# Reordered start-up of the causal attention layer: prologue steps of batches 0 and 1, one-off weight preparation, and the first row maxima

A Trainium2 kernel in Tile, reviewed for correctness before it was run.

## The reference

~~~python
import numpy as np
import jax
import jax.numpy as jnp
def _softmax(x, axis=-1):
    return jax.nn.softmax(x, axis=axis)
def _gelu(x):
    return jax.nn.gelu(x, approximate=True)
def _silu(x):
    return jax.nn.silu(x)
def _sigmoid(x):
    return jax.nn.sigmoid(x)
def _layernorm(x, axis=-1, eps=1e-05):
    m = jnp.mean(x, axis=axis, keepdims=True)
    v = jnp.var(x, axis=axis, keepdims=True)
    return (x - m) / jnp.sqrt(v + eps)
def _scatter_add(tgt, idx, src, axis=0):
    return tgt.at[idx].add(src)
def _segment_sum(src, seg, n):
    return jax.ops.segment_sum(src, seg, n)
kernel_name = 'mk_seq_preln_d2_jaxref_r8_8dbafa'
def setup_inputs(seed: int=0):
    np.random.seed(seed)
    _w = jnp.asarray
    def _L0_attn_setup():
        import jax, jax.numpy as jnp
        import numpy as np
        N_EMBD = 128
        N_HEAD = 16
        SEQ = 256
        BATCH = 2
        NEG = -1000000000.0
        key = jax.random.key(seed)
        k0, k1, k2 = jax.random.split(key, 3)
        return {'hidden_states': jax.random.normal(k0, (BATCH, SEQ, N_EMBD), dtype=jnp.float32), 'w_attn': jax.random.normal(k1, (3 * N_EMBD, N_EMBD), dtype=jnp.float32) * 0.02, 'b_attn': jnp.zeros((3 * N_EMBD,), dtype=jnp.float32), 'w_proj': jax.random.normal(k2, (N_EMBD, N_EMBD), dtype=jnp.float32) * 0.02, 'b_proj': jnp.zeros((N_EMBD,), dtype=jnp.float32)}
    _L0_attn_in = _L0_attn_setup()
    def _L0_ffn_setup():
        import jax, jax.numpy as jnp
        import numpy as np
        D_MODEL = 128
        D_FF = 512
        NUM_EXPERTS = 8
        TOP_K = 2
        key = jax.random.key(seed)
        ks = jax.random.split(key, 8)
        s_in = 1.0 / np.sqrt(D_MODEL)
        s_ff = 1.0 / np.sqrt(D_FF)
        x = jax.random.normal(ks[0], (2, 256, D_MODEL), dtype=jnp.float32)
        Wg = jax.random.uniform(ks[1], (D_MODEL, NUM_EXPERTS), minval=-s_in, maxval=s_in, dtype=jnp.float32)
        bg = jax.random.uniform(ks[2], (NUM_EXPERTS,), minval=-s_in, maxval=s_in, dtype=jnp.float32)
        W1 = jax.random.uniform(ks[3], (NUM_EXPERTS, D_MODEL, D_FF), minval=-s_in, maxval=s_in, dtype=jnp.float32)
        b1 = jax.random.uniform(ks[4], (NUM_EXPERTS, D_FF), minval=-s_in, maxval=s_in, dtype=jnp.float32)
        W2 = jax.random.uniform(ks[5], (NUM_EXPERTS, D_FF, D_MODEL), minval=-s_ff, maxval=s_ff, dtype=jnp.float32)
        b2 = jax.random.uniform(ks[6], (NUM_EXPERTS, D_MODEL), minval=-s_ff, maxval=s_ff, dtype=jnp.float32)
        return {'x': x, 'Wg': Wg, 'bg': bg, 'W1': W1, 'b1': b1, 'W2': W2, 'b2': b2}
    _L0_ffn_in = _L0_ffn_setup()
    def _L1_attn_setup():
        import jax, jax.numpy as jnp
        import numpy as np
        B, T, E, H = (2, 256, 128, 16)
        HD = E // H
        def _xavier(key, shape):
            limit = float(np.sqrt(6.0 / (shape[0] + shape[1])))
            return jax.random.uniform(key, shape, dtype=jnp.float32, minval=-limit, maxval=limit)
        key = jax.random.key(seed)
        kx, kq, kk, kv = jax.random.split(key, 4)
        return {'x': jax.random.normal(kx, (B, T, E), dtype=jnp.float32), 'w_Q': _xavier(kq, (E, E)), 'w_K': _xavier(kk, (E, E)), 'w_V': _xavier(kv, (E, E))}
    _L1_attn_in = _L1_attn_setup()
    def _L1_ffn_setup():
        import jax, jax.numpy as jnp
        import numpy as np
        BLOCK = 16
        _GRID = jnp.array([0.0, 0.5, 1.0, 1.5, 2.0, 3.0, 4.0, 6.0], dtype=jnp.float32)
        _MID = jnp.array([0.25, 0.75, 1.25, 1.75, 2.5, 3.5, 5.0], dtype=jnp.float32)
        def fp4_quant_dequant(x):
            shape = x.shape
            xb = x.reshape(shape[:-1] + (shape[-1] // BLOCK, BLOCK))
            scale = jnp.max(jnp.abs(xb), axis=-1, keepdims=True) / 6.0
            scale = jnp.maximum(scale, jnp.float32(1e-12))
            xn = xb / scale
            idx = jnp.searchsorted(_MID, jnp.abs(xn))
            q = _GRID[idx] * jnp.sign(xn) * scale
            return q.reshape(shape)
        def fp4_linear(x, w):
            xq = fp4_quant_dequant(x)
            wq = fp4_quant_dequant(w)
            return jnp.einsum('bsk,nk->bsn', xq, wq)
        key = jax.random.key(seed)
        k1, k2, k3, k4 = jax.random.split(key, 4)
        H, I = (128, 352)
        x = jax.random.normal(k1, (4, 512, H), dtype=jnp.float32)
        w_gate = jax.random.normal(k2, (I, H), dtype=jnp.float32) * 0.02
        w_up = jax.random.normal(k3, (I, H), dtype=jnp.float32) * 0.02
        w_down = jax.random.normal(k4, (H, I), dtype=jnp.float32) * 0.02
        return {'x': x, 'w_gate': w_gate, 'w_up': w_up, 'w_down': w_down}
    _L1_ffn_in = _L1_ffn_setup()
    _d = {'L0_attn_hidden_states': _L0_attn_in['hidden_states'], 'L0_attn_w_attn': _L0_attn_in['w_attn'], 'L0_attn_b_attn': _L0_attn_in['b_attn'], 'L0_attn_w_proj': _L0_attn_in['w_proj'], 'L0_attn_b_proj': _L0_attn_in['b_proj'], 'L0_ffn_Wg': _L0_ffn_in['Wg'], 'L0_ffn_bg': _L0_ffn_in['bg'], 'L0_ffn_W1': _L0_ffn_in['W1'], 'L0_ffn_b1': _L0_ffn_in['b1'], 'L0_ffn_W2': _L0_ffn_in['W2'], 'L0_ffn_b2': _L0_ffn_in['b2'], 'L1_attn_w_Q': _L1_attn_in['w_Q'], 'L1_attn_w_K': _L1_attn_in['w_K'], 'L1_attn_w_V': _L1_attn_in['w_V'], 'L1_ffn_w_gate': _L1_ffn_in['w_gate'], 'L1_ffn_w_up': _L1_ffn_in['w_up'], 'L1_ffn_w_down': _L1_ffn_in['w_down']}
    _x0 = _d['L0_attn_hidden_states']
    _d['L0_attn_hidden_states'] = jax.random.normal(jax.random.fold_in(jax.random.key(seed), 1), (16, 512, 128), dtype=_x0.dtype)
    del _x0
    return _d
def reference(L0_attn_hidden_states, L0_attn_w_attn, L0_attn_b_attn, L0_attn_w_proj, L0_attn_b_proj, L0_ffn_Wg, L0_ffn_bg, L0_ffn_W1, L0_ffn_b1, L0_ffn_W2, L0_ffn_b2, L1_attn_w_Q, L1_attn_w_K, L1_attn_w_V, L1_ffn_w_gate, L1_ffn_w_up, L1_ffn_w_down):
    def _L0_attn_ref(hidden_states, w_attn, b_attn, w_proj, b_proj):
        import jax, jax.numpy as jnp
        import numpy as np
        N_EMBD = 128
        N_HEAD = 16
        SEQ = 256
        BATCH = 2
        NEG = -1000000000.0
        B, S, E = hidden_states.shape
        H = N_HEAD
        D = E // H
        qkv = hidden_states @ w_attn.T + b_attn
        q, k, v = jnp.split(qkv, 3, axis=-1)
        split = lambda t: t.reshape(B, S, H, D).transpose(0, 2, 1, 3)
        q, k, v = (split(q), split(k), split(v))
        w = jnp.einsum('bhnd,bhmd->bhnm', q, k) * jax.lax.rsqrt(float(D))
        mask = jnp.tril(jnp.ones((S, S), dtype=jnp.float32))
        w = jnp.where(mask > 0, w, NEG)
        w = jax.nn.softmax(w, axis=-1)
        attn = jnp.einsum('bhnm,bhmd->bhnd', w, v)
        attn = attn.transpose(0, 2, 1, 3).reshape(B, S, E)
        return attn @ w_proj.T + b_proj
    def _L0_ffn_ref(x, Wg, bg, W1, b1, W2, b2):
        import jax, jax.numpy as jnp
        import numpy as np
        D_MODEL = 128
        D_FF = 512
        NUM_EXPERTS = 8
        TOP_K = 2
        gate_logits = jnp.einsum('bsd,de->bse', x, Wg) + bg
        gate_probs = jax.nn.softmax(gate_logits, axis=-1)
        topk_probs, topk_idx = jax.lax.top_k(gate_probs, TOP_K)
        topk_probs = topk_probs / jnp.sum(topk_probs, axis=-1, keepdims=True)
        onehot = jax.nn.one_hot(topk_idx, NUM_EXPERTS, dtype=x.dtype)
        weights = jnp.einsum('bske,bsk->bse', onehot, topk_probs)
        h = jnp.einsum('bsd,edf->bsef', x, W1) + b1
        h = jax.nn.gelu(h, approximate=False)
        y = jnp.einsum('bsef,efd->bsed', h, W2) + b2
        return jnp.einsum('bsed,bse->bsd', y, weights)
    def _L1_attn_ref(x, w_Q, w_K, w_V):
        import jax, jax.numpy as jnp
        import numpy as np
        B, T, E, H = (2, 256, 128, 16)
        HD = E // H
        def _xavier(key, shape):
            limit = float(np.sqrt(6.0 / (shape[0] + shape[1])))
            return jax.random.uniform(key, shape, dtype=jnp.float32, minval=-limit, maxval=limit)
        Bs, Ts, Es = x.shape
        q = (x @ w_Q).reshape(Bs, Ts, H, HD).transpose(0, 2, 1, 3)
        k = (x @ w_K).reshape(Bs, Ts, H, HD).transpose(0, 2, 1, 3)
        v = (x @ w_V).reshape(Bs, Ts, H, HD).transpose(0, 2, 1, 3)
        scores = jnp.einsum('bhtd,bhsd->bhts', q, k) / jnp.sqrt(jnp.asarray(HD, x.dtype))
        probs = jax.nn.softmax(scores, axis=-1)
        attn = jnp.einsum('bhts,bhsd->bhtd', probs, v)
        return attn.transpose(0, 2, 1, 3).reshape(Bs, Ts, H * HD)
    def _L1_ffn_ref(x, w_gate, w_up, w_down):
        import jax, jax.numpy as jnp
        import numpy as np
        BLOCK = 16
        _GRID = jnp.array([0.0, 0.5, 1.0, 1.5, 2.0, 3.0, 4.0, 6.0], dtype=jnp.float32)
        _MID = jnp.array([0.25, 0.75, 1.25, 1.75, 2.5, 3.5, 5.0], dtype=jnp.float32)
        def fp4_quant_dequant(x):
            shape = x.shape
            xb = x.reshape(shape[:-1] + (shape[-1] // BLOCK, BLOCK))
            scale = jnp.max(jnp.abs(xb), axis=-1, keepdims=True) / 6.0
            scale = jnp.maximum(scale, jnp.float32(1e-12))
            xn = xb / scale
            idx = jnp.searchsorted(_MID, jnp.abs(xn))
            q = _GRID[idx] * jnp.sign(xn) * scale
            return q.reshape(shape)
        def fp4_linear(x, w):
            xq = fp4_quant_dequant(x)
            wq = fp4_quant_dequant(w)
            return jnp.einsum('bsk,nk->bsn', xq, wq)
        gate = fp4_linear(x, w_gate)
        y = fp4_linear(x, w_up)
        h = jax.nn.silu(gate) * y
        return fp4_linear(h, w_down)
    x = L0_attn_hidden_states
    x = x + _L0_attn_ref(_layernorm(x, axis=-1), L0_attn_w_attn, L0_attn_b_attn, L0_attn_w_proj, L0_attn_b_proj)
    x = x + _L0_ffn_ref(_layernorm(x, axis=-1), L0_ffn_Wg, L0_ffn_bg, L0_ffn_W1, L0_ffn_b1, L0_ffn_W2, L0_ffn_b2)
    x = x + _L1_attn_ref(_layernorm(x, axis=-1), L1_attn_w_Q, L1_attn_w_K, L1_attn_w_V)
    x = x + _L1_ffn_ref(_layernorm(x, axis=-1), L1_ffn_w_gate, L1_ffn_w_up, L1_ffn_w_down)
    return x
_drawn_inputs = setup_inputs
def setup_inputs(seed=0):
    import zlib
    import numpy as np
    out = dict(_drawn_inputs(seed))
    spreads = {'L0_attn_b_attn': (0.0, 0.1), 'L0_attn_b_proj': (0.0, 0.1)}
    factors = {'L0_attn_w_attn': 6.105,
     'L0_ffn_b1': 3.876,
     'L0_ffn_b2': 2.779,
     'L1_ffn_w_gate': 5.917,
     'L1_ffn_w_up': 5.798,
     'L1_ffn_w_down': 5.827}
    for name, (base, spread) in spreads.items():
        noise = np.random.default_rng([zlib.crc32(name.encode()), seed]).standard_normal(out[name].shape)
        drawn = base * np.exp(spread * noise) if base else spread * noise
        out[name] = jnp.asarray(drawn.astype(out[name].dtype))
    for name, factor in factors.items():
        out[name] = (out[name] * factor).astype(out[name].dtype)
    return out
~~~

## The kernel before

This version passed the check below.

Parts that the change does not touch are left out, as marked.

~~~python
import math
from contextlib import ExitStack
import concourse.bass as bass
import concourse.tile as tile
from concourse import mybir
from concourse._compat import with_exitstack
F32 = mybir.dt.float32
BF16 = mybir.dt.bfloat16
I32 = mybir.dt.int32
F32R = mybir.dt.float32r
AF = mybir.ActivationFunctionType
ALU = mybir.AluOpType
AX = mybir.AxisListType
PSUM = bass.MemoryType.PSUM
P = 128
H = 16
D = 8
NI = 4
NS = 4
BLOCK = 16
EPS = 1e-5
MASKED = -float(2**30)
C_ID, C_MQ, C_MK, C_HM, C_ONE, C_REV, C_END = 0, 128, 256, 384, 388, 392, 400
# ... lines 24 to 49 left out
):
    nc = tc.nc
    B, S, E = x_in.shape
    NC = S // P
    NE, _, DFF = w1.shape
    NF = DFF // P
    TS = 512
    CAP = B * S + TS
    NT = 2 * B * S // TS + NE - 1
    ROW = E + 3
    I = w_gate.shape[0]
    SCALE = float(D) ** -0.5
    cp = ctx.enter_context(tc.tile_pool(name="const", bufs=1))
    cst = cp.tile([P, C_END], F32, name="cst")
# ... lines 64 to 66 left out
    xs = [cp.tile([P, NC, E], F32, name=f"x{b}") for b in range(B)]
    def fetch(b):
        return nc.sync.dma_start(out=xs[b], in_=x_in[b].rearrange("(c p) e -> p c e", p=P))
    fetch(0)
    wqkv_sb = cp.tile([E, 3 * E], F32, name="wqkv_sb")
    nc.scalar.dma_start(out=wqkv_sb, in_=wqkv)
    bqk_sb = cp.tile([E, 2], F32, name="bqk_sb")
    nc.scalar.dma_start(out=bqk_sb, in_=bqk)
    bv_sb = cp.tile([E, 1], F32, name="bv_sb")
    nc.scalar.dma_start(out=bv_sb, in_=bv.rearrange("o e -> e o"))
    wproj_sb = cp.tile([E, E], F32, name="wproj_sb")
    nc.scalar.dma_start(out=wproj_sb, in_=wproj)
    bproj_sb = cp.tile([1, E], F32, name="bproj_sb")
    nc.scalar.dma_start(out=bproj_sb, in_=bproj)
    wg_sb = cp.tile([E, NE], F32, name="wg_sb")
    nc.gpsimd.dma_start(out=wg_sb, in_=wg)
    bg_bc = cp.tile([P, 1, NE], F32, name="bg_bc")
    nc.gpsimd.dma_start(out=bg_bc[:, 0, :], in_=bg.partition_broadcast(P))
    w1q_sb = cp.tile([E, 3 * E], F32, name="w1q_sb")
    for j, w in enumerate((wq1, wk1, wv1)):
        nc.gpsimd.dma_start(out=w1q_sb[:, j * E : (j + 1) * E], in_=w)
    IC = 4
    IP = I // IC
    cuts = [(i, min(P, I - i)) for i in range(0, I, P)]
    wgT = cp.tile([E, I], F32, name="wgT")
    wuT = cp.tile([E, I], F32, name="wuT")
    wdT = cp.tile([P, len(cuts), E], F32, name="wdT")
    ident_bf = cp.tile([P, P], BF16, name="ident_bf")
    nc.vector.tensor_copy(ident_bf, ident)
    mask_bf = cp.tile([P, 2, P], BF16, name="mask_bf")
# ... lines 97 to 99 left out
    mhalf = cp.tile([P, NC], F32, name="mhalf")
    nc.gpsimd.memset(mhalf, -0.5)
    ones = cp.tile([1, P], F32, name="ones")
    nc.gpsimd.memset(ones, 1.0)
    route = ctx.enter_context(tc.tile_pool(name="route", bufs=1, space=bass.MemoryType.DRAM))
    x_rows = route.tile([NE * CAP + TS, ROW], F32, name="x_rows")
    y_rows = route.tile([NT * TS, E], F32, name="y_rows")
    slots = cp.tile([P, B, 2, NC], I32, name="slots")
    backs = cp.tile([P, B, 2, NC], I32, name="backs")
    tri = cp.tile([P, 3, P], BF16, name="tri")
# ... lines 110 to 113 left out
    first = cp.tile([P, NE], F32, name="first")
# ... lines 115 to 117 left out
    free = cp.tile([P, NE], F32, name="free")
    nc.vector.tensor_copy(free, first)
    last = {}
    def in_order(ins, queue="pe", passing=False):
        if queue in last:
            tc.add_manual_dep(
# ... lines 124 to 146 left out
    def layernorm_steps(pool, b, xn=None):
        xb = xs[b]
        st = {}
        def stats():
            t = pool.tile([P, NC, 6], F32, tag="ln_st", name="ln_st")
# ... lines 152 to 154 left out
        def moments():
            mv = pool.tile([P, NC, 2], F32, tag="ln_mv", name="ln_mv")
            for c in range(NC):
                vec.bn_aggr(mv[:, c, :], st["t"][:, c, :])
            ve = pool.tile([P, NC], F32, tag="ln_ve", name="ln_ve")
            vec.tensor_scalar(ve, mv[:, :, 1], EPS, None, ALU.add)
            rstd = pool.tile([P, NC], F32, tag="ln_rstd", name="ln_rstd")
            in_order(nc.gpsimd.tensor_tensor(rstd, ve, mhalf, ALU.pow), queue="pool")
            st["mv"], st["rstd"], st["ve"] = mv, rstd, ve
        def spread_of(tag):
            std = pool.tile([P, NC], F32, tag=tag, name=tag)
            in_order(nc.gpsimd.tensor_tensor(std, st["ve"], st["rstd"], ALU.mult), queue="pool")
            st["std"] = std
        def negate():
            nm = pool.tile([P, NC], F32, tag="ln_nm", name="ln_nm")
            vec.tensor_scalar(nm, st["mv"][:, :, 0], -1.0, None, ALU.mult)
            st["nm"] = nm
        def apply_all():
            to = pool.tile([P, NC, E], F32, tag="xn", name="xn")
# ... lines 174 to 179 left out
        def shift():
            nm = pool.tile([P, NC], F32, tag="ln_nm", name="ln_nm")
# ... lines 182 to 185 left out
        def apply(part):
            if part == 0:
                st["to"] = (
                    pool.tile([P, NC, E], F32, tag="xn", name="xn") if xn is None else xn()
# ... lines 190 to 201 left out
    def layernorm(pool, b, xn=None, by_act=False, by=None, turns=False):
        xb = xs[b]
        st = pool.tile([P, NC, 6], F32, tag="ln_st", name="ln_st")
        mv = pool.tile([P, NC, 2], F32, tag="ln_mv", name="ln_mv")
# ... lines 206 to 211 left out
        ve = pool.tile([P, NC], F32, tag="ln_ve", name="ln_ve")
        nc.vector.tensor_scalar(ve, mv[:, :, 1], EPS, None, ALU.add)
        rstd = pool.tile([P, NC], F32, tag="ln_rstd", name="ln_rstd")
        in_order(nc.gpsimd.tensor_tensor(rstd, ve, mhalf, ALU.pow), queue="pool")
        nm = pool.tile([P, NC], F32, tag="ln_nm", name="ln_nm")
        nc.vector.tensor_scalar(nm, mv[:, :, 0], -1.0, None, ALU.mult)
        if xn is None:
            xn = pool.tile([P, NC, E], F32, tag="xn", name="xn")
# ... lines 220 to 243 left out
    def transposed(pool, psum, src, tag, copy):
# ... lines 245 to 247 left out
        dst = pool.tile([P, S], F32, tag=tag, name=tag)
        copy(dst, ps)
        return dst
    def table(name, shape, dtype=F32):
        return cp.tile(shape, dtype, name=name)
# ... lines 253 to 256 left out
    NK = B * S // TS
# ... lines 258 to 282 left out
    def plan_tiles(pool):
        past = pool.tile([P, NT, NK], BF16, name="past", bufs=1)
        has = pool.tile([P, 2, NT, NE], BF16, name="has", bufs=1)
# ... lines 286 to 321 left out
        mine = pool.tile(wide, F32, name="mine", tag="pt", bufs=12)
# ... lines 323 to 333 left out
    def clear(e):
        in_order(nc.sync.dma_start(
            out=rows_of(x_rows, slice(e * CAP, e * CAP + TS)),
            in_=zeros.to_broadcast([P, TS // P, ROW]),
        ), queue="sp", passing=True)
    MAGIC, STEP = 1.5 * 2.0**22, 2.0**22 - 4
    def gate_steps(pool, for_dve, b0, NG, bias_gate):
        M = NG * NC
        st = {}
        def small(tag, n=NE, dtype=F32):
            t = pool.tile([P, 2 * NC, n], dtype, tag=tag, name=tag, bufs=1)
# ... lines 345 to 348 left out
        def rows_tile(u):
            st[u] = pool.tile([P, NC, ROW], F32, tag="xg", name="xg", bufs=3)
# ... lines 351 to 446 left out
    def fp4_steps(pool, b):
# ... lines 448 to 455 left out
        def largest():
            st["mx"] = pool.tile([P, S // BLOCK, 1], F32, tag="q_mx", name="q_mx")
# ... lines 458 to 462 left out
        def inverse():
            rc = pool.tile([P, S // BLOCK, 1], F32, tag="q_rc", name="q_rc")
# ... lines 465 to 472 left out
        def size():
            st["a"] = pool.tile([P, NC, E], F32, tag="q_a", name="q_a", bufs=1)
# ... lines 475 to 488 left out
    SM, SM_STEP = 4, 32
    def attention(layer):
# ... lines 491 to 499 left out
        front = actx.enter_context(tc.tile_pool(name=f"attn{layer}", bufs=2))
        pool = front
        keep = actx.enter_context(tc.tile_pool(name=f"keep{layer}", bufs=1))
        dram = actx.enter_context(
            tc.tile_pool(name=f"dram{layer}", bufs=2, space=bass.MemoryType.DRAM)
        )
        ps_s = actx.enter_context(tc.tile_pool(name=f"ps_s{layer}", bufs=2, space=PSUM))
        ring = {}
        def own_ring():
            ps_c = actx.enter_context(tc.tile_pool(name=f"ps_c{layer}", bufs=4, space=PSUM))
            ring["act"] = lambda name: ps_c.tile([P, S], F32, tag="c", name=name)
        if causal:
            own_ring()
        NP = 8
        NHF = 4
        NQK = 4
        def for_dve(name):
            return ps_s.tile([P, 2, S], F32, tag="s", name=name)
        def for_act(name):
            return ring["act"](name)
        wp = keep.tile([E, 2, E], F32, name="wp")
# ... lines 521 to 526 left out
        if causal:
            bp = keep.tile([E, 2], F32, name="bp")
# ... lines 529 to 533 left out
            bv_bc = keep.tile([E, P], F32, name="bv_bc")
            b_bc = keep.tile([P, 1, E], F32, name="b_bc")
            EG = E + NE
            wv = keep.tile([E, EG], F32, name="wv")
            wo = keep.tile([E, EG], F32, name="wo")
            bias_gate = keep.tile([P, 1, NE], F32, name="bias_gate")
            def turned_square(src, name):
                ps = for_dve("ps_w")[:, 0, 0:P]
                turn_to(ps, src)
                t = front.tile([P, S], F32, tag="av_sb", name=name)[:, 0:P]
                vec.tensor_copy(t, ps)
                return t
            def gate_weights():
                mean = front.tile([P, S], F32, tag="av_sb", name="mean")[:, 0:P]
# ... lines 548 to 551 left out
                vec.tensor_copy(wv[:, 0:E], w_sb[:, 2 * E : 3 * E])
            def projection_weights():
                vec.tensor_copy(bv_bc, bv_sb.to_broadcast([E, P]))
                ps = for_dve("ps_b")[:, 0, 0:P]
# ... lines 556 to 566 left out
        pat = keep.tile([P, 1], F32, name="pat")
# ... lines 568 to 570 left out
        zrow = dram.tile([4, 1, NC, P], F32, name="zrow", tag="zrow", bufs=1)
# ... lines 572 to 575 left out
        def strips(n, by_pool=False):
            q = keep.tile([P, NHF, S], F32R, name=f"q{n}")
            in_order(nc.gpsimd.memset(q.bitcast(F32), 0.0), queue="pool")
            k = keep.tile([P, NHF, S], F32R, name=f"k{n}")
# ... lines 580 to 586 left out
        def value_columns(n):
            va = keep.tile([P, NC, H, 32], F32, name=f"va{n}")
# ... lines 589 to 591 left out
        NV = 3 if causal else 2
# ... lines 593 to 595 left out
        def prologue(b):
# ... lines 597 to 601 left out
            def split(t):
# ... lines 603 to 609 left out
                hi = front.tile([P, S], F32R, tag="hi", name=f"hi{t}")
                lo = front.tile([P, S], F32R, tag="lo", name=f"lo{t}")
# ... lines 612 to 614 left out
                full = front.tile([P, S], F32, tag="full", name=f"full{t}", bufs=1)
# ... lines 616 to 622 left out
            def high(t):
                ps, hi, lo = st["split", t]
                act.activation(hi, ps, AF.Identity, bias=bp[:, t : t + 1])
            def low(t):
                ps, hi, lo = st["split", t]
                vec.scalar_tensor_tensor(
# ... lines 629 to 631 left out
            def parted(t):
                parts = []
                for u, part in enumerate(st["split", t][1:]):
                    d = dram.tile([P, S], F32, tag=f"d{t}{u}", name=f"d{t}{u}")
# ... lines 636 to 638 left out
            def spread(hf, only=None):
# ... lines 640 to 649 left out
                if b < 2 and causal:
                    in_order(ins, queue="sp")
                if only == 1:
                    return
                nc.sync.dma_start(out=qs[n][SM::SM_STEP].bitcast(F32), in_=zrow.rearrange("l o c p -> l o (c p)").to_broadcast([4, NHF, S]))
                mx = front.tile([P, NC, 2, NHF], F32, tag="mx", name="mx", bufs=3)
                halves[b, hf] = dict(q=qs[n], k=ks[n], mx=mx)
            def values():
# ... lines 658 to 679 left out
                raw = front.tile([P, NC, NE], F32, tag="raw", name="raw", bufs=4)
# ... lines 681 to 687 left out
            if causal:
# ... lines 689 to 693 left out
                def turn_it():
                    st["xn"] = ln["to"]
                    turn()
                def biased():
                    in_order(nc.gpsimd.tensor_tensor(
                        xs[b], xs[b], b_bc.to_broadcast([P, NC, E]), ALU.add
# ... lines 700 to 703 left out
                return dict(
                    stats=steps["stats"], moments=moments, apply=steps["apply_all"],
                    first_moments=first_moments, apply0=steps["apply0"], apply1=steps["apply1"],
                    spread=lambda: steps["spread_of"]("ln_sd"), turn=turn_it, biased=biased,
                    both=lambda: (split(0), split(1), high(0), high(1)),
                    low=lambda: (low(0), low(1)),
                    first=lambda: spread(0), values=values, second=lambda: spread(1),
                )
            steps, ln = layernorm_steps(front, b)
# ... lines 713 to 718 left out
            return dict(
                norm=norm, turn=turn, turn_of=turn_of, q=lambda: split(0), k=lambda: split(1),
                first=lambda: spread(0), values=values, second=lambda: spread(1),
                first_q=lambda: spread(0, 0), first_k=lambda: spread(0, 1),
                second_q=lambda: spread(1, 0), second_k=lambda: spread(1, 1),
                stats=steps["stats"], moments=moments_of, apply=steps["apply_all"],
            )
# ... lines 726 to 742 left out
            if causal:
                for j in range(2):
                    mm(s4[:, j, :, n - P : n], ident_bf, mask_bf[:, 0:m, :], start=False)
            in_order(
                nc.vector.tensor_reduce(hv["mx"][:, c, :, p0 : p0 + m], s4, AX.X, ALU.max),
                queue="dve",
            )
        def part_max(b, hf):
            hv = halves[b, hf]
            ml = front.tile([P, NC, 2, 2, NHF], F32R, tag="ml", name="ml")
            vec.tensor_copy(ml[:, :, :, 0, :], hv["mx"])
            vec.tensor_tensor(
                ml[:, :, :, 1, :], hv["mx"], ml[:, :, :, 0, :].bitcast(F32), ALU.subtract
            )
            hv["ml"] = ml
        def put_max(b, hf):
            hv = halves[b, hf]
            ml = hv.pop("ml")
            ps = for_act("ps_mx")
            flat = ml.rearrange("p c j l n -> p c (j l n)").bitcast(F32)
            R = 4 * NHF
            for c in range(NC):
                turn_to(ps[0:R, c * P : (c + 1) * P], flat[:, c, :])
            mT = front.tile([R, S], F32R, tag="mT", name="mT")
            act.copy(mT, ps[0:R, :])
            for p in range(NHF):
                nc.sync.dma_start(
                    out=hv["q"][SM::SM_STEP, p, :].bitcast(F32), in_=mT[p::NHF, :].bitcast(F32)
                )
        def main_parts(b, g):
            hv = halves[b, g // 2]
            va = state[b]["va"]
            pts = {}
            acc = {}
            def score(kc, pairs):
                q0 = kc * P if causal else 0
                n = S - q0
                m = len(pairs)
                tiles = [for_act("ps_sc") for j in range(2)]
                for u, i in enumerate(pairs):
                    p = 2 * (g % 2) + i
                    for j, ps in enumerate(tiles):
                        r = strip(j)
                        mm(
                            ps[:, u * n : (u + 1) * n],
                            hv["k"][r, p, kc * P : (kc + 1) * P], hv["q"][r, p, q0:S],
                        )
                for j, ps in enumerate(tiles):
                    pt = pool.tile([P, S], F32, tag="pt", name="pt", bufs=12 if causal else 8)
                    act.activation(pt[:, 0 : m * n], ps[:, 0 : m * n], AF.Exp, scale=SCALE)
                    if causal:
                        head = pt[:, 0 : m * n].rearrange("p (u n) -> p u n", u=m)[:, :, 0:P]
                        in_order(
                            nc.gpsimd.affine_select(
                                head, head, pattern=[[0, m], [1, P]], base=0,
                                channel_multiplier=-1, compare_op=ALU.is_ge, fill=0.0,
                            ),
                            queue="pool",
                        )
                    for u, i in enumerate(pairs):
                        pts[kc, i, j] = pt[:, u * n : (u + 1) * n]
            def attend(kc):
                if kc == 0:
                    acc[0] = for_act("ps_av")
                av = acc[0]
                q0 = kc * P if causal else 0
                for i in range(2):
                    for j in range(2):
                        s = 2 * j + i
                        mm(
                            av[32 * s : 32 * (s + 1), q0:S],
                            va[:, kc, NP * j + 2 * g + i, :],
                            pts.pop((kc, i, j)),
                            start=kc == 0, stop=kc == NC - 1,
                        )
            def leave():
                t = pool.tile([P, S], F32, tag="av_sb", name="av_sb")
                act.copy(t, acc.pop(0))
                return t
            return score, attend, leave
        def divide(b, g, t):
            st = state[b]
            if g == 0:
                st["at"] = pool.tile([P, NC, E], F32, tag="at", name="at")
            ps = for_dve("ps_d")[:, 0, :]
            for c in range(NC):
                cols = slice(c * P, (c + 1) * P)
                turn_to(ps[:, cols], t[:, cols])
            p3 = ps.rearrange("p (n k) -> p n k", k=32)
            rec = pool.tile([P, NC * 4, 1], F32, tag="rec", name="rec")
            vec.reciprocal(rec, p3[:, :, D : D + 1])
            at = st["at"].rearrange("p c (j n d) -> p (c j) (n d)", j=2, d=D)
            vec.tensor_tensor(
                at[:, :, 2 * D * g : 2 * D * (g + 1)].rearrange("p m (i d) -> p m i d", d=D),
                p3[:, :, 0:D].rearrange("p (m i) d -> p m i d", i=2),
                rec.rearrange("p (m i) o -> p m i o", i=2).to_broadcast([P, NC * 2, 2, D]),
                ALU.mult,
            )
        def turn_back(b):
            if causal:
                state[b]["aT"] = transposed(pool, for_act, state[b]["at"], "aT", act.copy)
        def finish(b):
            at = state[b]["at"]
            xf = xs[b].rearrange("p c e -> p (c e)")
            if causal:
                aT = state[b]["aT"]
                ps = for_dve("ps_o")
                for c in range(NC):
                    mm(ps[:, c // 2, EG * (c % 2) : EG * (c % 2 + 1)],
                       aT[:, c * P : (c + 1) * P], wo)
                p4 = ps[:, :, 0 : 2 * EG].rearrange("p b (c e) -> p b c e", e=EG)
                x4 = xs[b].rearrange("p (b c) e -> p b c e", b=2)
                vec.tensor_tensor(x4, x4, p4[:, :, :, 0:E], ALU.add)
                raw = state[b]["raw"]
                raws[b] = raw
                r4 = raw.rearrange("p (b c) e -> p b c e", b=2)
                vec.tensor_tensor(r4, r4, p4[:, :, :, E:EG], ALU.add)
            else:
                in_order(nc.gpsimd.tensor_tensor(
                    xf, xf, at.rearrange("p c e -> p (c e)"), ALU.add
                ), queue="pool")
            del state[b]
        LEAD = 3
        G = 4
        groups = [(b, g) for b in range(B) for g in range(G)]
        def parts(blocks):
            return [(0, 1)] if causal and 2 * blocks * P <= S else [(0,), (1,)]
        def max_steps(n):
            if n >= len(groups):
                return []
            b, g = groups[n]
            return [
                [(lambda c=c, u=u: row_max(b, g, c, u)) for u in parts(c + 1)]
                for c in reversed(range(NC))
            ]
        def max_done(n, step=None):
            if n < len(groups) and n % 2 == 1:
                at = groups[n][0], (n % G) // 2
                if step is None:
                    part_max(*at)
                    put_max(*at)
                else:
                    soon.setdefault(step, []).append(lambda: part_max(*at))
                    later.setdefault(step + (not causal), []).append(lambda: put_max(*at))
        soon, later, last_of = {}, {}, {}
        pro = {}
        if causal:
            pro = {b: prologue(b) for b in range(3)}
            def run(b, *names):
                for name in names:
                    pro[b][name]()
            run(0, "stats", "first_moments")
            fetch(1)
            weights_turned()
            run(0, "apply0", "apply1", "turn", "both")
            pattern()
            strips(0)
            run(1, "stats", "first_moments")
            run(0, "low", "first")
            strips(1)
            run(1, "apply0", "apply1", "turn", "both")
            value_columns(0)
            gate_weights()
            run(0, "spread", "values", "second")
            run(1, "low")
            strips(2)
            run(1, "first")
            value_columns(1)
            run(1, "spread", "values")
            strips(3)
            run(1, "second")
            projection_weights()
            run(0, "biased")
            run(1, "biased")
            in_order(fetch(2), queue="sp")
            for b in range(3, B):
                at = max(NC * G * (b - 2) - 20, 0)
                later.setdefault(at, []).append(lambda b=b: fetch(b))
            for e in range(NE + 1):
                later.setdefault(6 + 2 * e, []).append(lambda e=e: clear(e))
            for n in range(LEAD):
                for fs in max_steps(n):
                    for f in fs:
                        f()
                if n == 2:
                    value_columns(2)
                    run(2, "stats", "moments")
                max_done(n)
            for b in range(2, B):
                if b not in pro:
                    pro[b] = prologue(b)
                T = NC * G * (b - 2)
                for name, at, when in (
                    ("stats", -13, later), ("moments", -9, later), ("apply", 2, later),
                    ("biased", 3, later), ("turn", 6, later), ("values", 7, later),
                    ("both", 10, last_of), ("low", 11, later), ("first", 13, later),
                    ("second", 16, later),
                ):
                    if T + at >= 0:
                        when.setdefault(T + at, []).append(pro[b][name])
        else:
            for b in range(2, B):
                T = NC * G * (b - 2)
                p = pro[b] = prologue(b)
                for k in range(2):
                    p["gather", k], p["add", k] = collect_steps(front, b, k)
                for name, at in (
                    (("gather", 0), -12), (("gather", 1), -4), (("add", 0), -2), (("add", 1), -1),
                    ("stats", 1), ("moments", 3), ("apply", 5), ("turn_of", 7), ("q", 9),
                    ("k", 10), ("first_q", 12), ("first_k", 14), ("second_q", 16),
                    ("second_k", 18), ("values", 18),
                ):
                    if b > 2 or at > 0:
                        later.setdefault(T + at, []).append(p[name])
            hooks = {}
            def between(i, part, f):
                def run(misc):
                    ring["act"] = misc
                    f()
                hooks.setdefault((i, part), []).append(run)
            def start(b, i):
                p = pro[b] = prologue(b)
                between(i, 2, lambda: collect(front, b))
                between(i + 3, 0, p["norm"])
                for m, f in enumerate(("turn", "q", "k", "first")[: 4 - b]):
                    between(i + 4 + m // 2, 2 * (m % 2), p[f])
            for b in range(B):
                between(2 + 2 * b, 0, lambda b=b: places_back(front, b))
            between(0, 2, weights_turned)
            between(0, 2, pattern)
            for n in range(2):
                between(1 + n, 2, lambda n=n: strips(n))
            between(4, 2, lambda: value_columns(0))
            start(0, NE - 1)
            between(NE + 5, 0, pro[0]["values"])
            between(NE + 5, 2, pro[0]["second"])
            rows = [f for n in range(LEAD) for fs in max_steps(n) for f in fs]
            for m, f in enumerate(rows):
                between(NE + 6 + m // 3, m % 3, f)
            m = 2 * len(rows) // 3
            between(NE + 6 + m // 3, m % 3, lambda: max_done(1))
            start(1, 2 * NE - 1)
            for k in range(2):
                between(3 * NE + 4 + k, 2, pro[2]["gather", k])
                between(3 * NE + 8 + k, 2, pro[2]["add", k])
            moe(hooks)
            strict.update(orders)
            pool = actx.enter_context(tc.tile_pool(name="scores", bufs=2))
            keep = actx.enter_context(tc.tile_pool(name="keep", bufs=1))
            own_ring()
            for step, f in (
                (0, lambda: strips(2, True)), (1, pro[1]["first"]), (2, lambda: strips(3, True)),
                (3, pro[1]["second"]), (3, lambda: value_columns(1)), (6, pro[1]["values"]),
            ):
                later.setdefault(step, []).append(f)
        behind, left = [], []
        gate = {}
        def gate_after(b, step):
            ng = 2 if b < B - 4 else 1
            u = b % ng
            if u == 0:
                gate[0] = gate_steps(pool, for_dve, b, ng, bias_gate)
            f = gate[0]
            norm, ln = f["norm"](u)
            lane = gps if b < B - 2 else vec
            if ng == 2:
                steps = (
                    (1, 1), (2, 1), (3, 1), (4, 1), (9, 1), (10, 1), (9, 1), (10, 1), (11, 1),
                    (12, 1), (13, 1), (14, 0), (16, 1), (18, 1), (20, 1), (21, 1), (21, 1),
                )
            elif b < B - 2:
                steps = (
                    (1, 1), (2, 1), (3, 1), (4, 1), (9, 1), (10, 1), (6, 1), (7, 1), (8, 1),
                    (9, 1), (10, 1), (11, 0), (13, 1), (11, 1), (12, 1), (14, 1),
                )
            else:
                steps = (
                    (1, 1), (1, 1), (3, 1), (3, 1), (3, 2), (3, 2), (3, 2), (4, 1), (4, 1),
                    (4, 2), (5, 1), (6, 0), (5, 2), (6, 1), (6, 1), (5, 2),
                )
            todo = [
                norm["stats"], norm["moments"],
                lambda: f["logits"](u, lane, ln["rstd"], raws.pop(b)),
                norm["shift"], norm["apply0"], norm["apply1"],
            ]
            if u == ng - 1:
                todo += [
                    f["first_of_two"], f["second_of_two"], f["second_placed"], f["both"],
                    f["place"], f["taken"], f["shares"], lambda: f["slot"](1),
                    lambda: f["slot"](2),
                ]
                todo += [lambda v=v: f["fill"](v) for v in range(ng)]
            todo = list(zip(steps, todo))
            if u == ng - 1:
                d = max(steps)[0]
                rows = [(v, k, c) for v in range(ng) for k in range(2) for c in range(NC)]
                for m, r in enumerate(rows):
                    at = d + 1 + m
                    if b == B - 4:
                        at = 22 + m
                    elif b == B - 3:
                        at = 14 + m
                    todo.append(((at, 1), lambda r=r: f["send"](*r)))
                if b == B - 1:
                    todo.append(((d, 2), lambda: plan_tiles(pool)))
            whens = soon, later, last_of
            for (d, w), run in todo:
                whens[w].setdefault(step + d, []).append(run)
        def quantize_after(b, step):
            f = fp4_steps(front, b)
            if b == B - 1:
                return
            if b == B - 2:
                for name, d in zip(f, (2, 3, 4, 5, 5, 6, 7, 8, 9, 9, 10)):
                    later.setdefault(step + d, []).append(f[name])
                return
            for name, d in (
                ("stats", 2), ("moments", 4), ("apply", 5), ("largest", 6), ("scale", 6),
                ("inverse", 10), ("scaled", 11), ("size", 12), ("least", 13), ("down", 13),
                ("grid", 14),
            ):
                later.setdefault(step + d, []).append(f[name])
        maxima = []
        def first_maxima(now):
            for f in soon.pop(now, []):
                f()
            n, kc = divmod(now, NC)
            if kc == 0:
                rows[:] = max_steps(n + LEAD)
            if rows:
                maxima[:] = rows.pop(0)
                maxima.pop(0)()
        rows = []
        first_maxima(0)
        for n, (b, g) in enumerate(groups):
            nxt = n + LEAD
            score, attend, leave = main_parts(b, g)
            max_done(nxt, NC * (n + 1))
            for kc in range(NC):
                now = NC * n + kc
                scores = [lambda u=u: score(kc, u) for u in parts(NC - kc)]
                scores.pop(0)()
                if kc == 2 and left:
                    bb, gg, t = left.pop(0)
                    if not causal:
# ... lines 1088 to 1130 left out
    def quantized(pool, src, parts, n, dst, width=None, bufs=None):
# ... lines 1132 to 1135 left out
        def tmp(tag):
            t = pool.tile([P, width], F32, tag=f"{tag}{width}", name=f"{tag}{n}", bufs=bufs)
            return t[0:parts, 0:n]
        def small(tag):
            t = pool.tile([P, nb, 1], F32, tag=f"{tag}{n}", name=f"{tag}{n}")
# ... lines 1141 to 1157 left out
    def places_back(pool, b):
        NB = NK + 1
        if "back" not in tables:
            t = pool.tile([P, 2, NE, NB], F32, name="tile_at", bufs=1)
# ... lines 1162 to 1172 left out
            number = pool.tile([P, NE, NB], I32, name="number", bufs=1)
            nc.gpsimd.iota(number, pattern=[[NB, NE], [1, NB]], base=0, channel_multiplier=0)
            nf = pool.tile([P, NE, NB], F32, name="nf", bufs=1)
# ... lines 1176 to 1192 left out
        q = pool.tile(few, I32, tag="pb_q", name="pb_q", bufs=1)
        vec.tensor_scalar(q, own, TS.bit_length() - 1, None, ALU.logical_shift_right)
        qf = pool.tile(few, F32, tag="pb_f", name="pb_f", bufs=1)
        vec.tensor_copy(qf, q)
        hit = pool.tile(wide, F32, tag="pb_hit", name="pb_hit", bufs=1)
# ... lines 1198 to 1200 left out
        at = pool.tile(few, F32, tag="pb_at", name="pb_at", bufs=1)
# ... lines 1202 to 1205 left out
    def collect_steps(pool, b, k):
        st = {}
        def gather():
            got = pool.tile([P, NC, E], F32, tag="got", name="got")
# ... lines 1210 to 1225 left out
    def moe(hooks):
        ectx = ExitStack()
        pool = ectx.enter_context(tc.tile_pool(name="moe", bufs=2))
        ps_h = ectx.enter_context(tc.tile_pool(name="ps_h", bufs=2, space=PSUM))
        ps_y = ectx.enter_context(tc.tile_pool(name="ps_y", bufs=1, space=PSUM))
        ps_m = ectx.enter_context(tc.tile_pool(name="ps_me", bufs=1, space=PSUM))
        def misc(name):
            return ps_m.tile([P, S], F32, tag="m", name=name)
        tiles = {}
        def load(i):
# ... lines 1236 to 1239 left out
            xt = pool.tile([P, TS // P, ROW], F32, tag="xt", name="xt", bufs=4)
            nc.sync.dma_start(out=xt, in_=rows_of(x_rows, bass.ds(at, TS)))
            w1t = pool.tile([E, DFF], F32, tag="w1t", name="w1t", bufs=4)
            nc.sync.dma_start(out=w1t, in_=w1[bass.ds(e, 1)].rearrange("o e f -> e (o f)"))
            w2t = pool.tile([P, NF, E], F32, tag="w2t", name="w2t", bufs=4)
# ... lines 1245 to 1247 left out
            b1t = pool.tile([P, NF], F32, tag="b1t", name="b1t", bufs=4)
# ... lines 1249 to 1254 left out
            b2t = pool.tile([P, 1, E], F32, tag="b2t", name="b2t", bufs=4)
# ... lines 1256 to 1259 left out
        def enter(i):
# ... lines 1261 to 1263 left out
            w = pool.tile([P, TS // P, 1], F32, tag="wt", name="wt", bufs=3)
# ... lines 1265 to 1270 left out
        def hidden(i):
            t = tiles[i]
            h = pool.tile([P, NF, TS], F32, tag="h", name="h")
            for f in range(NF):
                ps = ps_h.tile([P, TS], F32, tag="h", name="ps_h")
# ... lines 1276 to 1278 left out
        def project(i):
            t = tiles.pop(i)
            ps = ps_y.tile([P, TS // P, E], F32, tag="y", name="ps_y")
# ... lines 1282 to 1287 left out
            y = pool.tile([P, TS // P, E], F32, tag="yt", name="yt")
# ... lines 1289 to 1294 left out
        def ffn_weights():
            parts_ = {}
            def lead(name, w):
                raw = pool.tile([IP, IC, E], F32, tag="raw_w", name="raw_w", bufs=1)
                nc.sync.dma_start(out=raw, in_=w.rearrange("(c p) e -> p c e", p=IP))
                q = pool.tile([P, IC * E], F32, tag="q_w", name="q_w", bufs=1)
# ... lines 1301 to 1316 left out
            def trail():
                raw = pool.tile([E, I], F32, tag="raw_w", name="raw_d", bufs=1)
                nc.sync.dma_start(out=raw, in_=w_down)
                q = pool.tile([P, IC * E], F32, tag="q_w", name="q_d", bufs=1)[:, 0:I]
# ... lines 1321 to 1358 left out
    def gated_ffn():
        fctx = ExitStack()
        pool = fctx.enter_context(tc.tile_pool(name="ffn", bufs=2))
        ps_g = fctx.enter_context(tc.tile_pool(name="ps_gu", bufs=2, space=PSUM))
        ps_m = fctx.enter_context(tc.tile_pool(name="ps_mf", bufs=3, space=PSUM))
        ps_o = fctx.enter_context(tc.tile_pool(name="ps_of", bufs=1, space=PSUM))
        NB = I // BLOCK
        U = NC // 2
        def misc(name):
            return ps_m.tile([P, S], F32, tag="m", name=name)
# ... lines 1369 to 1375 left out
        def scaled_back(b):
            xq = pool.tile([P, NC, E], F32, tag="xq", name="xq")
# ... lines 1378 to 1384 left out
        def up(b, c):
            if c == 0:
                st[b]["h"] = pool.tile([P, NC, I], F32, tag="hid", name="hid", bufs=4)
            cols = slice(c * P, (c + 1) * P)
            ps = ps_g.tile([P, 2, 512], F32, tag="gu", name="ps_gu")
# ... lines 1390 to 1395 left out
        def largest(b, u):
            if u == 0:
                for name in ("mx", "sc", "rc"):
                    st[b][name] = pool.tile([P, NC, NB], F32, tag=f"f_{name}", name=f"f_{name}")
# ... lines 1400 to 1410 left out
        def size(b):
            st[b]["a"] = pool.tile([P, NC, I], F32, tag="f_a", name="f_a")
# ... lines 1413 to 1420 left out
        def hidden_turned(b, j):
            if j == 0:
                st[b]["hT"] = pool.tile([P, len(cuts), S], F32, tag="hT", name="hT")
# ... lines 1424 to 1428 left out
        def down(b):
            ps = ps_o.tile([P, S], F32, tag="o", name="ps_o")
# ... lines 1431 to 1438 left out
        def leave(b):
            xf = xs[b].rearrange("p c e -> p (c e)")
            vec.tensor_tensor(xf, xf, st.pop(b)["o"], ALU.add)
            nc.sync.dma_start(out=out[b].rearrange("(c p) e -> p c e", p=P), in_=xs[b])
        f = list(fp4_steps(pool, B - 1).values())
        ends = {1: 2, 2: 1, 3: 3, 4: 1, 5: 1, 6: 2, 7: 1}
        for b in range(3):
# ... lines 1446 to 1480 left out
    later_pool = ctx.enter_context(tc.tile_pool(name="grids", bufs=1))
    grids = [later_pool.tile([P, NC, E], BF16, name=f"grid{b}") for b in range(B)]
    scales = [later_pool.tile([P, S // BLOCK, 1], F32, name=f"scale{b}") for b in range(B)]
# ... lines 1484 to 1497 left out
def kernel(**inputs):
# ... lines 1499 to 1503 left out
    E = x.shape[-1]
# ... lines 1505 to 1529 left out
    for name, a in host.items():
        a = np.ascontiguousarray(a)
        arrays[f"in_{name}_dram"] = a
        args.append(
            nc.dram_tensor(
# ... lines 1535 to 1537 left out
    args.append(nc.dram_tensor("out_0_dram", x.shape, F32, kind="ExternalOutput").ap())
# ... lines 1539 to 1543 left out
~~~

## The change

The change brings the first row maxima of the causal layer forward. Batch 0's second half of the q/k strips and batch 1's `low` step are traced earlier. Work that the first group does not need is gathered in `behind_first()`: the gate and projection weights, the rest of batch 1's prologue, the biases and the third fetch. That function is called once the maxima of group 0 have been issued, so those instructions fill in behind the critical path.

~~~diff
--- before.py
+++ after.py
@@ -899,23 +899,25 @@
             strips(0)
             run(1, "stats", "first_moments")
             run(0, "low", "first")
             strips(1)
+            run(0, "second")
             run(1, "apply0", "apply1", "turn", "both")
+            run(1, "low")
             value_columns(0)
-            gate_weights()
-            run(0, "spread", "values", "second")
-            run(1, "low")
+            run(0, "spread", "values")
             strips(2)
             run(1, "first")
-            value_columns(1)
-            run(1, "spread", "values")
-            strips(3)
-            run(1, "second")
-            projection_weights()
-            run(0, "biased")
-            run(1, "biased")
-            in_order(fetch(2), queue="sp")
+            def behind_first():
+                gate_weights()
+                value_columns(1)
+                run(1, "spread", "values")
+                strips(3)
+                run(1, "second")
+                projection_weights()
+                run(0, "biased")
+                run(1, "biased")
+                in_order(fetch(2), queue="sp")
             for b in range(3, B):
                 at = max(NC * G * (b - 2) - 20, 0)
                 later.setdefault(at, []).append(lambda b=b: fetch(b))
             for e in range(NE + 1):
@@ -923,8 +925,10 @@
             for n in range(LEAD):
                 for fs in max_steps(n):
                     for f in fs:
                         f()
+                if n == 0:
+                    behind_first()
                 if n == 2:
                     value_columns(2)
                     run(2, "stats", "moments")
                 max_done(n)
~~~

## The check

The check is the build for the chip, then a run in the instruction-level simulator with its race detector on. The run must end, and the outputs must be finite and agree with the reference within bounds. The ways it can end:

A. it passes
B. a data race: two accesses to the same memory (SBUF, PSUM or DRAM) that nothing orders, a PSUM bank conflict among them
C. a semaphore race: a wait that different increments can meet, or an increment or clear that is not ordered with a wait and can change what the wait sees
D. deadlock or hang: instructions wait on each other for ever, whether the build finds the cycle, the simulator stops, or the run times out
E. NaN or inf turns up in an output or on the way
F. wrong values: finite, but they differ from the reference by more than the check allows
G. a read of memory that was never written or still holds another tile's data, or an access out of bounds
H. the build refuses the kernel: no space, an operand or instruction that the hardware rules do not allow, or a check of the builder such as low-precision accumulation
I. the chip stops the program with an error

## The review, before the run

Only trace order changes, so the question is which step now precedes the step that produces its input. Tile derives its read-after-write edges from the order of the code. A read traced before its only write gets no edge to that write.

**`wv` (SBUF, `keep`, [E, EG]): least trust.** It is allocated only under `if causal:` with `EG = E + NE = 136` columns. The visible writer is in `gate_weights()`: `vec.tensor_copy(wv[:, 0:E], w_sb[:, 2 * E : 3 * E])`. The elided lines beside it, after the `mean` tile, should fill columns E to EG with the centred gate weights.

A consumer is the causal `values` step. It allocates `raw` of [P, NC, NE] and needs the spread from the preceding `spread` step. `finish` later adds `p4[:, :, :, E:EG]` to the same `raw`. The body of the matmul is elided, but packing V weights and gate columns into one EG-wide operand has no other visible purpose.

- Before: `gate_weights()`, then `run(0, "spread", "values", "second")`, so the write preceded the read.
- After: `run(0, "spread", "values")` runs directly. `gate_weights()` sits inside `behind_first()`, which is called only under `if n == 0:` in the `LEAD` loop, after every row maximum of group 0.

`run` calls `pro[b][name]()` at once, and `values=values` is not deferred. Batch 0's four chunks of value matmuls therefore name `wv` before any instruction has written it. When the write comes, it is ordered after the matmuls as write-after-read, which is the wrong direction. The `in_order` chains cannot repair this.

`wv` is a one-buffer tile with no earlier generation, so no older valid copy exists. Tile gives a slot at the first write, so the read either names a tile without a slot or reads never-written bytes. If the read got through, NaN would enter `va0` and `raw`. Batch 1 is safe, because its `values` follows `gate_weights()` inside `behind_first()`.

**`q0..q3`, `k0..k3`.** `strips(0)` and `strips(1)` precede batch 0's `first` and the moved `second`. `strips(2)` precedes batch 1's `first`, and `strips(3)` precedes its `second`. `pattern()` is still ahead of all of them. Safe.

**`hi`/`lo` (two buffers).** Two splits per batch fill both slots. Batch 0's `low` and `first` are traced before batch 1's `both`, so the old readers precede the new writers. `low(1)` still follows `both(1)`. Safe.

**DRAM parts `d{t}{u}` (two buffers).** One generation per batch serves batches 0 and 1. Moving batch 0's `second` earlier only shortens its use. Safe.

**`mx` (three buffers) and `halves`.** Group 0 needs `halves[0, 0]`, set by `first`. Group 2 needs `halves[0, 1]`, set by the earlier `second`. Batch 1's two halves are registered in `first` and in `behind_first()`. The first of the three live tiles is consumed by `part_max` at n = 1. No slot cycle is visible.

**`va0`, `va1`.** `value_columns(0)` precedes batch 0's `values`, and `value_columns(1)` precedes batch 1's. Safe.

**`wo`, `b_bc`, `bv_bc`.** `projection_weights()` still precedes `biased` for both batches and any `finish`. Safe.

**PSUM.** `row_max` and `turned_square` use `for_dve` (two slots of tag `s`), and each use is evacuated in code order. Interleaving weight preparation between groups 0 and 1 adds no held tile.

**Semaphores and races.** All waits are generated by Tile, and the SP-queue `in_order` edges follow the new trace order consistently. `in_order(fetch(2), queue="sp")` still comes after batch 1's spreads.

**Numerics.** No arithmetic changes. If `wv` were ready, the results would be the same.

The uncertainty is mostly about how the unwritten `wv` is reported: as an unwritten read, as a build refusal, as a slot deadlock, or as NaN.

A 4%, B 1%, C 1%, D 10%, E 11%, F 2%, G 61%, H 9%, I 1%

Forecast: G.

## The result

The version read memory that it had not written, or went out of bounds.

~~~text
RuntimeError: Attempt to read data for sbuf tensor wv_160 (id: 62) accessed memory that's uninitialized
~~~

## The repair

A later version passed the same check. Against the failing version:

~~~diff
--- before.py
+++ after.py
@@ -898,23 +898,24 @@
             pattern()
             strips(0)
             run(1, "stats", "first_moments")
             run(0, "low", "first")
             strips(1)
             run(0, "second")
             run(1, "apply0", "apply1", "turn", "both")
             run(1, "low")
             value_columns(0)
-            run(0, "spread", "values")
+            run(0, "spread")
             strips(2)
             run(1, "first")
             def behind_first():
                 gate_weights()
+                run(0, "values")
                 value_columns(1)
                 run(1, "spread", "values")
                 strips(3)
                 run(1, "second")
                 projection_weights()
                 run(0, "biased")
                 run(1, "biased")
                 in_order(fetch(2), queue="sp")
             for b in range(3, B):
~~~

## Which parts matter

Each of these was run through the same check:

- only the part of the repair at lines 912 to 912 (from `value_columns(1)`) of the failing version: read memory that it had not written, or went out of bounds, as before

## Why

The fault is an order of tracing. In the causal start-up, `run` is immediate: `for name in names: pro[b][name]()`. The failing version has `run(0, "spread", "values")` directly after `value_columns(0)`, while `gate_weights()` has been moved into `behind_first()`. That function is called only under `if n == 0:` in the `LEAD` loop, after group 0's row maxima have been traced.

The tile concerned is `wv = keep.tile([E, EG], F32, name="wv")`, in a pool of one buffer. Its visible writer is in `gate_weights()`: `vec.tensor_copy(wv[:, 0:E], w_sb[:, 2 * E : 3 * E])`. Lines 548 to 551 are left out and may write the remaining columns, E to EG.

The body of `values` is also left out, so the reader cannot be quoted. The runs identify it all the same. The message names `wv_160`, and the passing version differs only in where batch 0's `values` step stands.

In the order of the code, the steps are as follows.

1. `values` of batch 0 is traced and names `wv`. No earlier instruction has written it, so no read-after-write edge arises.
2. `strips(2)`, batch 1's `first` and group 0's maxima are traced.
3. `gate_weights()` writes `wv`. Against the earlier reader this can only be a write-after-read, so the write would be held behind the read.

The read met bytes that had never been written; the message does not say whether the build or the simulator raised it: "Attempt to read data for sbuf tensor wv_160 (id: 62) accessed memory that's uninitialized". Before the change, `gate_weights()` stood immediately ahead of `run(0, "spread", "values", "second")`, so the same read was covered.

The repair has two halves. It shortens the early call to `run(0, "spread")`, and it adds `run(0, "values")` right after `gate_weights()` in `behind_first()`.

The second half alone was run, at line 912, and failed as before. The early `values` was still there and still read `wv` first; tracing the step again later does nothing for that first read. With `gate_weights()` left in `behind_first()`, taking away the early call is therefore necessary.

Taking it away without adding the later call is not run. It would leave batch 0's `values` out altogether, and the later stages use `state[b]["va"]` and `state[b]["raw"]`. By the code, both halves are needed.

Together they cure the fault, since the weights are now written in trace order before their reader. The moved step is still early enough: the first consumers of `va` and `raw` are `attend` and `finish`, traced in the group loop after the `LEAD` loop. Batch 1's `values` always followed `gate_weights()` in `behind_first()`.

The earlier `second` of batch 0, the earlier `low` of batch 1 and the delayed `projection_weights()` all stay in the passing version, so none of them is by itself enough to cause the failure.

The evidence does not settle which columns of `wv` the failing instruction read. It also does not show whether moving only `gate_weights()` back ahead of batch 0's `values` would pass; that is not run.

## On a chip

Yes, if the program reached a chip it would do harm: batch 0's `values` step would use whatever SBUF held at `wv` before the copy, and the generated order would keep the copy behind it, so batch 0's attention output and gate logits would most likely be wrong. This rests on the code and on the order of tracing; no chip run was made.

## The review in hindsight

The review forecast G and named the right tile and the right pair of steps. The deciding step was to ask, for each call moved into `behind_first()`, which step left outside uses its output: "`run(0, "spread", "values")` runs directly. `gate_weights()` sits inside `behind_first()`". It closed the escape routes too, noting that `run` is not deferred and that `wv` has one buffer and no earlier generation.

It inferred the reader from the shape of `wv` and from `raw`, and said the matmul body was elided. The result and the passing version together confirm the inference.

One detail is loose. On `mx` it speaks of "the first of the three live tiles", but by `part_max` at n = 1 four such tiles have been requested: two for batch 0 and two for batch 1. What keeps this safe is that a slot is taken at the first write, and only the first tile has been written by then. The slip had no bearing on the forecast.

## What to carry to other kernels

When set-up work is deferred to shorten a critical path, list what each deferred step writes and look for readers among the steps left in front of it. Tile draws its edges from the order of the code, so a read traced before its tile's only write gets no protection, and the later write is merely ordered behind it. Adding the reader again after the writer does not help while the early call remains; the run with only that half of the repair failed as before.
